# A change to a kernel

A Trainium2 kernel in raw Bass. Each change is traced through the code before it is run; then its result is given, and at the end why.

## The inputs

From the reference program:

~~~python
kernel_name = 'mk_metaformer_d2_conv_nchw256_r4_e6bd26'
~~~

The reference program's inputs, by name, type and shape:

~~~text
x: float32 [8, 64, 32, 32]
L0_conv_Wq: float32 [128, 64]
L0_conv_bq: float32 [128]
L0_conv_Wk: float32 [16, 64]
L0_conv_bk: float32 [16]
L0_conv_Wv: float32 [16, 64]
L0_conv_bv: float32 [16]
L0_conv_Wout: float32 [64, 128]
L0_conv_bout: float32 [64]
L0_ffn_Wr: float32 [64, 8]
L0_ffn_br: float32 [8]
L0_ffn_W1: float32 [8, 64, 128]
L0_ffn_b1: float32 [8, 128]
L0_ffn_W2: float32 [8, 128, 64]
L0_ffn_b2: float32 [8, 64]
L0_ffn_gamma: float32 [64]
L0_ffn_beta: float32 [64]
L1_conv_weight: float32 [64, 64, 3, 3]
L1_ffn_gate_w: float32 [64, 8]
L1_ffn_gate_b: float32 [8]
L1_ffn_W1: float32 [8, 64, 128]
L1_ffn_b1: float32 [8, 128]
L1_ffn_W2: float32 [8, 128, 64]
L1_ffn_b2: float32 [8, 64]
~~~

## The kernel

This version passes the check below. Parts that the changes do not touch are left out, as marked.

~~~python
from contextlib import ExitStack
import numpy as np
import concourse.bass as bass
from concourse import mybir
F32 = mybir.dt.float32
F32R = mybir.dt.float32r
I32 = mybir.dt.int32
ALU = mybir.AluOpType
ACT = mybir.ActivationFunctionType
X = mybir.AxisListType.X
B, C, H, W = 8, 64, 32, 32
S = H * W
P = 128
TILES = S // P
PAIRS = B // 2
HEADS, KD = 8, 16
E, F = 8, 128
UNITS = 4 * PAIRS
UT_ = 2
HALF = S // 2
TAPS = 9
CAPACITY = float(-(-B * S * 5 // (4 * E)))
LN_C_EPS, LN_T_EPS = 1e-6, 1e-5
K_ID, K_CEN, K_IC, K_HEAD, K_REV, K_PAIR, K_HL = 0, 128, 256, 512, 520, 528, 530
K_N = 532
def steps_of(eng, sem, base=0):
    return Steps(eng, sem, base)
class Steps:
    def __init__(self, eng, sem, base):
        self.eng, self.sem, self.base, self.n = eng, sem, base, 0
    def done(self, instruction):
        instruction.then_inc(self.sem, 1)
        self.n += 1
    def wait(self):
        self.eng.wait_ge(self.sem, self.base + self.n)
def ge(eng, sem, value):
    if not isinstance(value, int) or value > 0:
        eng.wait_ge(sem, value)
RING = (("f", 0, 0), ("f", 1, 0), ("f", 2, 0), ("a", 0, 2), ("f", 3, 0), ("f", 4, 0), ("a", 1, 2), ("f", 5, 0), ("f", 6, 0),
        ("f", 7, 0))
def turns():
    n = {}
    for b in range(-2, B):
        for layer, k, ahead in RING:
            if 0 <= b + ahead < B:
                n[layer, k, b + ahead] = len(n)
# ... lines 47 to 53 stand in the diff
        "b_gates_turned f_hidden3 f_hidden4 a_vT0+1 f_output5-1 a_vT1+1 f_output6-1 b_conv0+1 b_conv1+1 "
        "a_hidden1+2 b_to_tokens+1 a_output+2 f_output7-1 a_z_turned+2 f_output0 f_hidden5 f_output1 f_hidden6 "
        "f_hidden7 b_to_channels+1 f_bias"
    ).split(),
    vec=(
        "f_gated0 f_gated1 b_residual+1 b_centre+1 f_gated2 b_ss+1 a_sum+2 f_gated3 a_ss0+2 b_normalise+1 f_gated4 "
        "a_zn+2 a_residual+2 b_logits+1 a_centre+2 b_probs+1 a_ss1+2 b_first+1 b_second+1 b_weights+1 "
        "a_normalise+2 f_gated5 f_gated6 f_gated7"
    ).split(),
    act=(
        "a_select+2 b_channels f_gelu6-1 f_gelu7-1 b_exp a_square1+1 f_gelu0 f_gelu1 f_gelu2 a_hidden0+2 "
        "b_gates_out a_image0+1 a_image1+1 f_gelu3 f_gelu4 b_scale+1 a_hidden1+2 a_z_copy+2 b_square+1 f_result-1 "
        "a_square0+2 f_gelu5"
    ).split(),
)
ATTENTION_PLAN = dict(
    pool=(
        "qnorm3-2 rstd2_1-2 qnorm0-1 rstd2_2-2 qnorm1-1 rstd2_3-2 rstd1_0 rstd1_1 qnorm2-1 rstd2_0-1"
    ).split(),
    pe=(
        "queries2+1 kv_to_tokens+1 residual3 u_to_channels0 context+1 attend3 context_turned+1 q_to_channels0+1 "
        "u_to_channels1 context_out+1 centre0+2 set_outputs+2 centre1+2 residual0+1 set_fold+2 queries3+1 "
        "q_to_channels1+1 attend0+1 residual1+1 u_to_channels2 xn_to_channels0+2 attend1+1 xn_to_channels1+2 "
        "keys_values0+2 keys_values1+2 q_to_channels2+1 set_second-2 queries0+2 queries1+2 residual2+1 "
        "q_to_channels3+1 u_to_channels3 attend2+1"
    ).split(),
    vec=(
        "sum_squares2_0-2 set_bo-1 query_sum3-2 normalise2_0-2 key_max-1 query_max0-1 sum_squares2_1-2 "
        "query_max1-1 normalise2_1-2 query_sum0-1 set_layer1-2 sum_squares2_2-2 order_rows1 key_norm-1 "
        "pick_context-1 query_sum1-1 block_diagonal-1 sum_squares2_3-2 set_fold+2 normalise2_2-2 query_max2-1 "
# ... lines 84 to 108 left out
def pair_periods(name, parts):
    parts, plan = dict(parts), ATTENTION_PLAN[name]
    assert sorted(parts) == sorted(name for name, _ in parts_of(plan))
    for p in range(-MOST_AHEAD, PAIRS + MOST_AHEAD):
        period(p, p % 2, plan, parts,
               lambda name, p, ahead: p + ahead == 0 or 0 < p + ahead < PAIRS and not name.startswith("set_"))
def largest(vec, steps, p, n, vals, rev, m, eq, rank, q, onehot):
    wide = [p, n, E]
    steps.wait()
    steps.done(vec.tensor_reduce(m, vals, X, ALU.max))
    steps.wait()
    if n == 1:
        steps.done(vec.scalar_tensor_tensor(rank, vals, m, rev.unsqueeze(1), ALU.is_equal, ALU.mult))
    else:
        steps.done(vec.tensor_tensor(eq, vals, m.unsqueeze(2).broadcast_to(wide), ALU.is_equal))
        steps.wait()
        steps.done(vec.tensor_tensor(rank, eq, rev.unsqueeze(1).broadcast_to(wide), ALU.mult))
    steps.wait()
    steps.done(vec.tensor_reduce(q, rank, X, ALU.max))
    steps.wait()
    steps.done(vec.tensor_tensor(onehot, rank, q.unsqueeze(2).broadcast_to(wide), ALU.is_equal))
def without(vec, steps, rest, first, probs):
    steps.wait()
    steps.done(vec.scalar_tensor_tensor(rest, first, -2.0, probs, ALU.mult, ALU.add))
def build(nc, x, consts, wqb, bq2, wkv, bkv, wout, bout2, wr, br, w1a, b1a, w2ta, b2ta, gammab, betab,
          wconv, wcs, gw, gbb, w1b, b1b, w2b, b2b, selb, out):
    ctx = ExitStack()
    with ctx:
        def sb(name, shape, dt=F32):
            return ctx.enter_context(nc.sbuf_tensor(name, shape, dt))
# ... lines 139 to 153 left out
        BQ2 = sb("BQ2", [C, P])
        row0 = sb("row0", [P, 1])
        row0_64 = sb("row0_64", [P, 1])
        other = sb("other", [P, 1])
        row32 = sb("row32", [P, 1])
        WKV = sb("WKV", [P, C])
        BKV = sb("BKV", [C, 1])
        WOUT = sb("WOUT", [C, P])
        BOUT2 = sb("BOUT2", [C, C])
        WOC = sb("WOC", [P, P])
        WR = sb("WR", [P, E])
        BR = sb("BR", [E, E])
        W1stage = sb("W1stage", [P, E, F])
        W1A = sb("W1A", [P, E, F])
        B1A = sb("B1A", [F, E])
        HB = sb("HB", [F, 4, S])
        W2TA = HB[0:C, 0, :].rearrange("p (e f) -> p e f", f=F)
        W2A = sb("W2A", [F, E, C])
        B2TA = sb("B2TA", [C, E])
        B2A = sb("B2A", [E, 2, C])
        GAMMA = sb("GAMMA", [P, C])
        BETA = sb("BETA", [P, C])
        WCstage = W1stage[:, 0:5, :].rearrange("p a n -> p (a n)")[:, 0:TAPS * C].rearrange("p (t c) -> p t c", c=C)
        WC = sb("WC", [P, 3, 5, C], F32R)
        WCS = W1stage[:, 0:5, :].rearrange("p a n -> p (a n)")[:, 0:C * TAPS]
        CSCALE = sb("CSCALE", [P, 1])
        GWstage = sb("GWstage", [P, E])
        GW = sb("GW", [P, 2, E])
        GBB = sb("GBB", [P, TILES, E])
# ... lines 183 to 189 stand in the diff
        U = sb("U", [P, B, TILES, C])
        UT = sb("UT", [P, B, 4, P])
        USUM = sb("USUM", [P, B, 4])
        XR = T[:, :, :, :].rearrange("p (q i) t c -> p q (i t c)", i=2)
        SQ1 = sb("SQ1", [P, TILES, P])
        ss1 = sb("ss1", [P, 2 * TILES])
        var1 = sb("var1", [P, 2 * TILES])
# ... lines 197 to 203 stand in the diff
        r01 = sb("r01", [32, 2])
        KVT = sb("KVT", [P, TILES, C])
        Z = sb("Z", [32, HEADS, KD])
        BD = sb("BD", [P, 2, HEADS, KD])
        M = sb("M", [P, 2, 2, P])
        qmax = sb("qmax", [P, 32])
        QS = sb("QS", [P, 2, 512])
        qsum = sb("qsum", [P, 32])
        rqsum = sb("rqsum", [P, 2, 32])
        QT = sb("QT", [P, 2, 4, P])
        SQ2 = sb("SQ2", [P, 2, 4, C])
        ss2 = sb("ss2", [P, 2, 4])
        var2 = sb("var2", [P, 2, 4])
        rstd2 = sb("rstd2", [P, 2, 4])
        US = sb("US", [P, 2, 4, 2, C], F32R)
        BOR = US[0:C].rearrange("p k r a c -> p (k r a c)")[:, 0:256]
        pow_half = sb("pow_half", [P, 2 * TILES])
        u8 = sb("u8", [P, E])
        R = sb("R", [E, 32, E])
        RV = sb("RV", [E, 16, 1])
        Rq = sb("Rq", [E, 2, 1])
        vals = sb("vals", [E, 4])
        D2 = sb("D2", [E, B, 4])
        wdT = sb("wdT", [E, E])
        B2C = sb("B2C", [P, B])
        WI = sb("WI", [P, B, 4])
        IDX = sb("IDX", [1, B * 2], I32)
        gelu_table = sb("gelu_table", [E, 1])
        W1S = sb("W1S", [P, 2, F])
# ... lines 233 to 235 left out
        ZA, SQA, ZN, ZG = (tiles(XN[:, k // 2, (k % 2) * HALF:(k % 2 + 1) * HALF]) for k in range(4))
# ... lines 237 to 247 left out
        VP = sb("VP", [P, 2, H + 2, W + 2], F32R)
        CV = sb("CV", [P, HALF])
        TF = QT[:, :, :, :].rearrange("p k r (h c) -> p k r h c", c=C)
        sumB = sb("sumB", [P, TILES])
        XB = SQ1[:, :, 0:C]
        SQB = SQ1[:, :, C:P]
        ssB = sb("ssB", [P, TILES])
        varB = sb("varB", [P, TILES])
        rstdB = sb("rstdB", [P, TILES])
        EN = tiles(QS[:, 0, :])
        ET = sb("ET", [P, 2, HALF])
        G = sb("G", [P, 9, TILES, E])
        gv = sb("gv", [P, 4, TILES])
        gq = sb("gq", [P, 2, TILES])
        CW = sb("CW", [P, E * TILES])
        GT = sb("GT", [P, 2, P])
        SLOTS = [HB[:, k, :] for k in range(4)] + [XC[:, k, :] for k in range(2, 4)]
        HG = [[SLOTS[(E * b + e) % len(SLOTS)] for e in range(E)] for b in range(B)]
        ZC = QS[:, 1, :]
        OUT = W1stage[0:C, :, :].rearrange("p a n -> p (a n)")
        spread = nc.dram_tensor("spread", (B, E, S), F32).ap()
        ps = ctx.enter_context(nc.psum_tensor("ps", [P, 8, HALF], F32))
        s = {name: sem(name) for name in (
            "ld_const", "ld_x0", "ld_x1", "ld_x2", "ld_x3", "ld_att", "ld_ffn0", "ld_conv", "ld_ffn1", "memsets", "set_dve", "set_w2",
            "set_woc", "set_bo", "set_wocev", "set_w2ev", "set_b2ev", "set_fold", "set_folded",
            "x", "centred", "sq1", "ss1", "var1", "rstd1", "xn_tok", "xnT", "xn", "kv_ps", "kv", "kmax", "kexp",
            "rk", "kvT_ps", "kvT", "ctx", "z", "ctxT", "bd", "m_ps", "m",
            "q_ps", "qmax", "qsub", "qexp", "qsum", "rqsum", "qnorm", "qT_ps", "qT", "at_open", "att", "t_res", "sq2",
            "ss2", "var2", "rstd2", "u", "uT_ps", "uT",
            "router_dve", "router_pe", "router_act",
# ... lines 278 to 284 stand in the diff
        SA = ps[:, 0:2, :].rearrange("p a n -> p (a n)")
        Q_BANK, QT_BANK, AT_BANK, UT_BANK = (2, 3), 4, (5, 6), 7
        MEMSETS = 8
        A_BANK, B_BANK, ACC_BANK = 0, 1, (2, 7)
        H_BANKS = ((3, 4), (5, 6))
        HID = [ps[:, k[0]:k[1] + 1, :].rearrange("p a n -> p (a n)") for k in H_BANKS]
        TURN = turns()
        def image(tile, b):
# ... lines 293 to 300 stand in the diff
            sp.dma_start(K[:, :], consts).then_inc(s["ld_const"], 16)
            sp.dma_start(XR[:, 0, :], xp[0]).then_inc(s["ld_x0"], 16)
            for dst, src in ((WKV[:, :], wkv), (BKV[:, :], bkv), (WQB[:, :], wqb), (BQ2[:, :], bq2),
                             (WOUT[:, :], wout), (BOUT2[:, :], bout2), (BETA[:, :], betab)):
                sp.dma_start(dst, src).then_inc(s["ld_att"], 16)
            for p in range(1, PAIRS):
                for h in range(2):
                    sp.dma_start(XC[:, p, h * HALF:(h + 1) * HALF].rearrange("p (y x) -> p y x", x=W),
                                 xp[p].rearrange("p (y h x) -> p h y x", h=2, x=W)[:, h]).then_inc(s[f"ld_x{p}"], 16)
            for dst, src in ((WR[:, :], wr), (BR[:, :], br), (W1A[:, :, :], w1a), (B1A[:, :], b1a),
                             (W2TA[:, :, :], w2ta), (B2TA[:, :], b2ta), (GAMMA[:, :], gammab)):
                sp.dma_start(dst, src).then_inc(s["ld_ffn0"], 16)
            for dst, src in ((GWstage[:, :], gw), (GBB[:, :, :], gbb), (B1B[:, :], b1b),
# ... lines 314 to 322 stand in the diff
            def store(b):
                sp.wait_ge(s["f_out"], b + 1)
                sp.dma_start(out[b], OUT).then_inc(s["f_stored"], 16)
            for b in range(B):
                sp.wait_ge(s["b_cwt"], b + 1)
                sp.dma_start(spread[b].rearrange("e (t n) -> (e t) n", n=P), GT[0:E * TILES, b % 2, :]).then_inc(s["b_out"], 16)
                sp.wait_ge(s["b_out"], 16 * (b + 1))
# ... lines 330 to 335 stand in the diff
            sp.wait_ge(s["f_stored"], 16 * B)
        @block.gpsimd
        def _(pool):
# ... lines 339 to 345 stand in the diff
                pool.tensor_tensor(out_, var, pow_half[:, 0:n], ALU.pow).then_inc(s[rstd_sem], 1)
            def rstd1(h):
                def part(p, par):
                    cols = slice(h * TILES, (h + 1) * TILES)
                    rstd(var1[:, cols], rstd1_[:, cols], TILES, 2 * p + h + 1, "var1", "rstd1")
                return part
            def qnorm(g):
                def part(p, par):
                    n = 4 * p + g
                    pool.wait_ge(s["rqsum"], n + 1)
                    q = QS[:, n % 2, :].rearrange("p (g d) -> p g d", d=KD)
                    pool.tensor_tensor(q, q, rqsum[:, n % 2, :].unsqueeze(2).broadcast_to([P, 32, KD]), ALU.mult)\
                        .then_inc(s["qnorm"], 1)
                return part
            def rstd2_(g):
                def part(p, par):
                    n = 4 * p + g
                    rstd(var2[:, n % 2, :], rstd2[:, n % 2, :], 4, n + 1, "var2", "rstd2")
                return part
            pool.wait_ge(s["memsets"], 1)
            pair_periods("pool", [(f"rstd1_{h}", rstd1(h)) for h in range(2)]
                         + [(f"{name}{g}", part(g)) for g in range(4)
                            for name, part in (("qnorm", qnorm), ("rstd2_", rstd2_))])
            def a_rstd(k):
# ... lines 370 to 377 stand in the diff
            def centre(h):
                def part(p, par):
                    if p == 0:
                        pe.wait_ge(s["x"], h + 1)
                        pe.wait_ge(s["ld_const"], 16)
                    else:
                        pe.wait_ge(s[f"ld_x{p}"], 2 * 16)
                        pe.wait_ge(s[("bd", "m")[h]], p)
                    for t in range(4 * h, 4 * h + 4):
                        ins = mm(SA[:, t * P:(t + 1) * P], XC[:, p, t * P:(t + 1) * P], cen, start=True, stop=True)
                    ins.then_inc(s["centred"], 1)
                return part
            def xn_to_channels(h):
                def part(p, par):
                    pe.wait_ge(s["xn_tok"], 2 * p + h + 1)
                    for t in range(4 * h, 4 * h + 4):
                        ins = pe.transpose(SA[:, t * P:(t + 1) * P], XNT[:, t, :], ident)
                    ins.then_inc(s["xnT"], 1)
                return part
            def keys_values(h):
                def part(p, par):
                    pe.wait_ge(s["xn"], 2 * p + h + 1)
                    if p == 0:
                        pe.wait_ge(s["set_folded"], 2)
                    mm(ps[0:C, h, :], WKV[:, :], XN[:, p % 2, h * HALF:(h + 1) * HALF], start=True, stop=True)\
                        .then_inc(s["kv_ps"], 1)
                return part
            def kv_to_tokens(p, par):
                pe.wait_ge(s["kexp"], p + 1)
                for t in range(TILES):
                    ins = pe.transpose(SA[:, t * C:(t + 1) * C], KV[:, t * P:(t + 1) * P], ident[0:C, 0:C])
                ins.then_inc(s["kvT_ps"], 1)
            def context(p, par):
                pe.wait_ge(s["kvT"], p + 1)
                for t in range(TILES):
                    ins = mm(ps[0:32, 1, 0:32], KVT[:, t, 0:32], KVT[:, t, 32:64], start=(t == 0), stop=(t == TILES - 1))
                ins.then_inc(s["ctx"], 1)
            def context_turned(p, par):
                pe.wait_ge(s["z"], 2 * (p + 1))
                mm(ps[:, 0, 0:32], Z[:, :, :].rearrange("p h e -> p (h e)"), ident[0:32, 0:32], start=True, stop=True)\
                    .then_inc(s["ctxT"], 1)
            def context_out(p, par):
                pe.wait_ge(s["bd"], p + 1)
                if p == 0:
                    pe.wait_ge(s["set_wocev"], 1)
                    pe.wait_ge(s["set_dve"], SET_BO)
                    pe.wait_ge(s["memsets"], 3)
                mm(ps[:, 1, 0:2 * P], ones_r[:, :], BOR, start=True, stop=False, skip_group_check=True)
                for i in range(2):
                    ins = mm(ps[:, 1, i * P:(i + 1) * P], BD[:, i].rearrange("p h d -> p (h d)"), WOC[:, :],
                             start=False, stop=(i == 1), skip_group_check=True)
                ins.then_inc(s["m_ps"], 1)
            def queries(g):
                def part(p, par):
# ... lines 432 to 438 left out
                    for j in range(UT_):
                        t = g + 4 * j
                        ins = mm(q[:, j * 256:(j + 1) * 256], XN[:, p % 2, t * P:(t + 1) * P], WQB[:, :],
# ... lines 442 to 454 left out
            def residual(g):
                def part(p, par):
# ... lines 457 to 463 left out
                    for j in range(UT_):
                        t = g + 4 * j
                        both = a[:, j * 256:(j + 1) * 256].rearrange("p (i x c) -> p i x c", i=2, x=2)
                        mm(both[:, :, 0, :], XC[:, p, t * P:(t + 1) * P], ident, start=(j == 0), stop=False,
                           is_transpose=True, skip_group_check=True)
                        ins = mm(both[:, :, 1, :], XC[:, p, t * P:(t + 1) * P], cen, start=False, stop=False,
                                 skip_group_check=True)
                    ins.then_inc(s["at_open"], 1)
                return part
            def attend(g):
                def part(p, par):
# ... lines 475 to 478 left out
                    for r in range(4):
                        ins = mm(a[:, r * P:(r + 1) * P], QT[:, n % 2, r, :], M[:, p % 2, r % 2, :],
                                 start=False, stop=(r == 3), skip_group_check=True)
# ... lines 482 to 494 left out
            def set_fold(p, par):
                pe.wait_ge(s["set_dve"], SET_FOLD)
                pe.wait_ge(s["ld_att"], LD_ATT)
                mm(ps[:, 5, 0:256], FOLD, WQB[:, :], start=True, stop=True)
                mm(ps[:, 5, 256:256 + C], FOLD, WKV[:, :], start=True, stop=True).then_inc(s["set_fold"], 1)
            def set_outputs(p, par):
                pe.wait_ge(s["ld_const"], 16)
                pe.wait_ge(s["ld_att"], LD_ATT)
                mm(ps[:, 6, 0:P], WOUT[:, :], ic[0:C, 0:P], start=True, stop=True).then_inc(s["set_woc"], 1)
                mm(ps[0:C, 7, 0:P], BOUT2[:, :], ic[0:C, 0:P], start=True, stop=True).then_inc(s["set_bo"], 1)
            def set_second(p, par):
                pe.wait_ge(s["ld_ffn0"], LD_FFN0)
                pe.wait_ge(s["qsub"], UNITS)
                for e in range(E):
                    ins = mm(ps[:, Q_BANK[0], e * C:(e + 1) * C], W2TA[:, e, :], ic[0:C, C:P], start=True, stop=True)
                ins.then_inc(s["set_w2"], 1)
                mm(ps[0:E, Q_BANK[1], 0:C], B2TA[:, :], ic[0:C, C:P], start=True, stop=True).then_inc(s["set_w2"], 1)
# ... lines 512 to 523 left out
            rp.done(mm(r_ps[0:E, 0:E], u8[:, :], WR[:, :], start=True, stop=True))
            pe.wait_ge(s["router_dve"], RD_P1)
            rp.done(mm(r_ps[0:E, 0:E], ones[:, 0:E], R[:, 1, :], start=True, stop=True))
            pe.wait_ge(s["router_dve"], RD_D2)
            rp.done(mm(ps[:, UT_BANK, 0:4 * B], ones[:, :], D2[:, :, :].rearrange("p b k -> p (b k)"),
# ... lines 529 to 533 left out
            rp.done(mm(ps[:, UT_BANK, 0:B], B2A[:, :, :].rearrange("p h c -> p (h c)"), wdT[:, :], start=True, stop=True))
            def half(c):
                return slice(c * C, (c + 1) * C)
            def first_layer(layer, k, b, weights, tokens):
                n = TURN[layer, k, b]
                ge(pe, s["gelu"], n - 1)
                for c in range(2):
                    mm(ps[:, H_BANKS[n % 2][c], :], weights[half(c), :], tokens(half(c)),
# ... lines 542 to 547 left out
            def a_output(b, par):
                ge(pe, s["a_img"], 2 * b)
                for k in range(2):
                    pe.wait_ge(s["a_sel"], 4 * b + 2 * k + 2)
                    pe.wait_ge(s["gelu"], TURN["a", k, b] + 1)
                    for c in range(2):
                        ins = mm(ps[c * C:(c + 1) * C, A_BANK, :], W2S[:, k, :], HA[:, k, c * HALF:(c + 1) * HALF],
                                 start=(k == 0), stop=(k == 1), skip_group_check=True)
# ... lines 556 to 561 left out
            def a_vT(h):
                def part(b, par):
                    pe.wait_ge(s["a_vlo"], b + 1)
                    ge(pe, s["a_img"], 2 * b + h)
# ... lines 566 to 570 left out
            def b_conv(k):
                def part(b, par):
                    if k == 0:
                        pe.wait_ge(s["a_img"], 2 * b + 2)
                        ge(pe, s["b_cwt"], b)
                    for r in range(2 * k, 2 * k + 2):
                        for dx in range(3):
                            ins = mm(ps[:, B_BANK, :],
                                     WC[:, dx, 3 - r:5 - r, :].rearrange("p k c -> p (k c)"),
                                     VP[:, par, r:r + H - 1:2, dx:dx + W], start=(r == 0 and dx == 0),
                                     stop=(r == 3 and dx == 2), skip_group_check=True)
# ... lines 582 to 587 left out
                    ins = pe.transpose(ps[:, B_BANK, j * P:(j + 1) * P], CV[:, j * P:(j + 1) * P], ident)
                ins.then_inc(s["b_cvT"], 1)
            def b_to_channels(b, par):
                pe.wait_ge(s["b_en"], b + 1)
                for j in range(4):
                    ins = pe.transpose(ps[:, B_BANK, j * P:(j + 1) * P], EN[:, 2 * j:2 * j + 2, :].rearrange("p h c -> p (h c)"),
                                       ident)
                ins.then_inc(s["b_eT"], 1)
            def b_gates(b, par):
                pe.wait_ge(s["b_et"], b + 1)
                for j in range(4):
                    ins = mm(ps[:, B_BANK, j * 2 * E:(j + 1) * 2 * E], ET[:, par, j * P:(j + 1) * P],
                             GW[:, :, :].rearrange("p h e -> p (h e)"), start=True, stop=True)
                ins.then_inc(s["b_gate"], 1)
            def b_gates_turned(b, par):
                pe.wait_ge(s["b_top"], 16 * (b + 1))
                pe.transpose(ps[0:E * TILES, B_BANK, 0:P], CW[:, :], ident).then_inc(s["b_cwT"], 1)
            def acc(b):
                return ps[:, ACC_BANK[b % 2], :]
            def f_hidden(e):
                def part(b, par):
                    if e == 0:
                        pe.wait_ge(s["b_et"], b + 1)
                    first_layer("f", e, b, W1B[:, e, :], lambda rows: ET[rows, par, :])
                return part
            def f_start(b, par):
                pe.wait_ge(s["b_t"], b + 1)
                ge(pe, s["f_out"], b - 1)
                for j in range(4):
                    ins = mm(acc(b)[:, j * P:(j + 1) * P], TF[:, par, j].rearrange("p h c -> p (h c)"), ident,
# ... lines 618 to 628 stand in the diff
                    for c in range(2):
                        ins = mm(acc(b)[c * C:(c + 1) * C, :], W2B[:, e, :], HG[b][e][:, c * HALF:(c + 1) * HALF],
                                 start=False, stop=(e == E - 1), skip_group_check=True)
                    ins.then_inc(s["f_w2"], 1)
                return part
            pe.wait_ge(s["set_dve"], SET_F1)
            periods(PLAN["pe"], dict(
                [(f"f_hidden{e}", f_hidden(e)) for e in range(E)]
                    + [(f"a_hidden{k}", a_hidden(k)) for k in range(2)]
                    + [("a_output", a_output), ("a_z_turned", a_z_turned), ("a_vT0", a_vT(0)), ("a_vT1", a_vT(1)),
                       ("b_conv0", b_conv(0)), ("b_conv1", b_conv(1)), ("b_to_tokens", b_to_tokens), ("b_to_channels", b_to_channels),
                       ("b_gates", b_gates), ("b_gates_turned", b_gates_turned)]
                    + [("f_start", f_start), ("f_bias", f_bias)]
                    + [(f"f_output{e}", f_output(e)) for e in range(E)]))
        @block.vector
        def _(vec):
            vr = vec.tensor_reduce
            tt = vec.tensor_tensor
            st = steps_of(vec, s["set_dve"])
            def split(hi, lo, whole):
                st.done(vec.tensor_copy(hi, whole))
                st.wait()
                st.done(tt(lo, whole, f32(hi), ALU.subtract))
            def set_fold(p, par):
                vec.wait_ge(s["ld_const"], 16)
                st.done(vec.tensor_copy(ident_r[:, :], ident))
                st.done(tt(row0[:, :], ident[:, 0:1], ident[:, C:C + 1], ALU.add))
                st.wait()
                st.done(vec.tensor_scalar(row0_64[:, :], row0[:, :], -float(C), None, ALU.mult))
                st.done(vec.tensor_scalar(other[:, :], row0[:, :], -1.0, 1.0, ALU.mult, ALU.add))
                st.done(tt(FOLD, ident, cen, ALU.subtract))
                st.wait()
                st.done(vec.scalar_tensor_tensor(FOLD, FOLD, row0_64[:, 0:1], ident, ALU.mult, ALU.add))
                assert st.n == SET_FOLD
            def set_bo(p, par):
                st.done(tt(row32[:, :], ident[:, 0:1], ident[:, 32:33], ALU.add))
                vec.wait_ge(s["set_bo"], 1)
                vec.wait_ge(s["ld_att"], LD_ATT)
                st.done(vec.tensor_copy(BOB[:, C:P], ps[0:C, 7, C:P]))
                st.wait()
                st.done(vec.scalar_tensor_tensor(BOB[:, 0:C], BETA[0:C, :], row32[0:C, 0:1], ps[0:C, 7, 0:C],
                                                 ALU.mult, ALU.add))
                st.wait()
                view = BOR.rearrange("p (k n) -> p k n", n=P)
                both = BOB.unsqueeze(1).broadcast_to([C, 2, P])
                st.done(vec.tensor_copy(view, both))
                st.wait()
                st.done(tt(view[32:C], both[32:C], f32(view[32:C]), ALU.subtract))
                assert st.n == SET_BO
            def set_conv(p, par):
                vec.wait_ge(s["ld_conv"], 16)
                st.done(vec.tensor_scalar(WCstage, WCstage, 0.0, 2.0, ALU.is_gt, ALU.mult))
                st.wait()
                vec.wait_ge(s["memsets"], 6)
                st.done(vec.tensor_scalar(WC[:, :, 1:4, :], WCstage.rearrange("p (x y) c -> p x y c", x=3), -1.0, None,
                                          ALU.add))
                assert st.n == SET_SIGNS
                vec.wait_ge(s["ld_conv"], 32)
                st.done(vr(CSCALE[:, :], WCS, X, ALU.add, apply_absolute_value=True))
                st.wait()
                st.done(vec.tensor_scalar(CSCALE[:, :], CSCALE[:, :], 1.0 / (C * TAPS), None, ALU.mult))
                assert st.n == SET_CONV
            def set_layer1(p, par):
                vec.wait_ge(s["ld_ffn1"], LD_FFN1)
# ... lines 693 to 698 stand in the diff
                vec.tensor_scalar(var, ss, 1.0 / C, eps, ALU.mult, ALU.add).then_inc(s[var_sem], 1)
            def order_rows(h):
                def part(p, par):
                    if p > 0:
                        return
                    vec.wait_ge(s["ld_x0"], 16)
                    vec.tensor_copy(XC[:, p, h * HALF:(h + 1) * HALF].rearrange("p (y x) -> p y x", x=W),
                                    XR[:, p, :].rearrange("p (y h x) -> p h y x", h=2, x=W)[:, h])\
                        .then_inc(s["x"], 1)
                return part
            def sum_squares1(h):
                def part(p, par):
                    vec.wait_ge(s["sq1"], 2 * p + h + 1)
                    cols = slice(h * TILES, (h + 1) * TILES)
                    vr(ss1[:, cols], SQ1[:, 4 * h:4 * h + 4, :].rearrange("p t (b c) -> p (t b) c", b=2), X, ALU.add)\
                        .then_inc(s["ss1"], 1)
                    variance(ss1[:, cols], var1[:, cols], LN_C_EPS, 2 * p + h + 1, "ss1", "var1")
                return part
            def normalise1(h):
                def part(p, par):
                    vec.wait_ge(s["rstd1"], 2 * p + h + 1)
                    tt(XNT[:, 4 * h:4 * h + 4, :].rearrange("p t (b c) -> p (t b) c", b=2), tiles(ps[:, h, :]),
                       rstd1_[:, h * TILES:(h + 1) * TILES].unsqueeze(2).broadcast_to([P, TILES, C]), ALU.mult)\
                        .then_inc(s["xn_tok"], 1)
                return part
            def key_max(p, par):
                vec.wait_ge(s["kv"], 2 * p + 2)
                vr(nkmax[:, :], KV[0:32, :], X, ALU.max, negate=True).then_inc(s["kmax"], 1)
            def key_norm(p, par):
# ... lines 728 to 739 left out
            def block_diagonal(p, par):
                vec.wait_ge(s["ctxT"], p + 1)
                for i in range(2):
                    ins = tt(BD[:, i], ps[:, 0, i * KD:(i + 1) * KD].unsqueeze(1).broadcast_to([P, HEADS, KD]),
                             headmask.unsqueeze(2).broadcast_to([P, HEADS, KD]), ALU.mult)
                ins.then_inc(s["bd"], 1)
            def query_max(g):
                def part(p, par):
# ... lines 748 to 750 left out
                    ge(vec, s["qsub"], n)
# ... lines 752 to 755 left out
                    tt(QS[:, n % 2, :].rearrange("p (g d) -> p g d", d=KD), q,
                       qmax[:, :].unsqueeze(2).broadcast_to([P, 32, KD]), ALU.subtract).then_inc(s["qsub"], 1)
                return part
            def query_sum(g):
                def part(p, par):
                    n = 4 * p + g
                    vec.wait_ge(s["qexp"], n + 1)
                    ge(vec, s["rqsum"], n)
# ... lines 764 to 775 left out
            def normalise2(g):
                def part(p, par):
# ... lines 778 to 782 left out
                    tt(U[:, 2 * p:2 * p + 2, UT_ * g:UT_ * g + UT_, :], a[:, :, :, 1, :],
# ... lines 784 to 799 left out
            rd.done(vec.scalar_tensor_tensor(R[:, 0, :], ps[0:E, QT_BANK, 0:E], 1.0 / S, BR[:, :], ALU.mult, ALU.add))
            def softmax(src, dst, m, a_step):
                rd.wait()
# ... lines 803 to 805 left out
                rd.wait()
# ... lines 807 to 810 left out
            rd.done(vec.tensor_scalar(R[:, 3, :], ps[0:E, QT_BANK, 0:E], float(S), CAPACITY, ALU.mult, ALU.max))
            rd.done(vec.tensor_scalar(R[:, 5, :], ps[0:E, QT_BANK, 0:E], float(S), CAPACITY, ALU.mult, ALU.is_gt))
            rd.wait()
            rd.done(vec.reciprocal(R[:, 4, :], R[:, 3, :]))
            rd.wait()
            rd.done(vec.tensor_scalar(R[:, 4, :], R[:, 4, :], CAPACITY, -1.0, ALU.mult, ALU.add))
            rd.wait()
            rd.done(tt(R[:, 4, :], R[:, 4, :], R[:, 5, :], ALU.mult))
            rd.wait()
# ... lines 820 to 826 left out
            rd.wait()
            rd.done(tt(RV[:, 10], RV[:, 6], RV[:, 7], ALU.subtract))
# ... lines 829 to 831 left out
            rd.wait()
            rd.done(vec.reciprocal(vals[:, 0:1], RV[:, 9]))
            rd.wait()
            rd.done(tt(vals[:, 1:2], RV[:, 8], vals[:, 0:1], ALU.mult))
            rd.done(vec.tensor_scalar(vals[:, 2:4], Rq[:, :, 0], -1.0, float(E), ALU.mult, ALU.add))
            rd.wait()
            rd.done(tt(D2[:, :, :], vals[:, :].unsqueeze(1).broadcast_to([E, B, 4]),
# ... lines 839 to 841 left out
            rd.wait()
# ... lines 843 to 846 left out
            rd.wait()
# ... lines 848 to 861 left out
            def split_tokens(whole, parts, b, hi, lo, read):
                ge(vec, s[read], 2 * b)
                vec.tensor_copy(parts[:, :, 0, :], whole[:, :, :]).then_inc(s[hi], 1)
                vec.wait_ge(s[hi], b + 1)
                tt(parts[:, :, 1, :], whole[:, :, :], f32(parts[:, :, 0, :]), ALU.subtract).then_inc(s[lo], 1)
            def a_sum(b, par):
                vec.wait_ge(s["a_zT"], b + 1)
                tt(by_pairs(ZA), paired(ps[:, A_BANK, :]), by_pairs(image(U, b)), ALU.add).then_inc(s["a_z"], 1)
# ... lines 870 to 875 left out
            def a_zn(b, par):
                vec.wait_ge(s["a_rstd"], 2 * b + 1)
                tt(ZN[:, :, :], ZA[:, :, :], bcast(rstdA[:, :]), ALU.mult).then_inc(s["a_zn"], 1)
                vec.wait_ge(s["a_zn"], b + 1)
                tt(ZG, ZN, GAMMA[:, :].unsqueeze(1).broadcast_to([P, TILES, C]), ALU.mult).then_inc(s["a_zg"], 1)
            def a_residual(b, par):
                vec.wait_ge(s["a_zg"], b + 1)
                tt(TAS[par][:, :, :], image(T, b), ZG[:, :, :], ALU.add).then_inc(s["a_t"], 1)
# ... lines 884 to 889 left out
            def a_normalise(b, par):
                vec.wait_ge(s["a_rstd"], 2 * b + 2)
                tt(V[:, :, :], XA[:, :, :], bcast(rstdA[:, :]), ALU.mult).then_inc(s["a_v"], 1)
                vec.wait_ge(s["a_v"], b + 1)
                split_tokens(V, VS, b, "a_vhi", "a_vlo", "a_vT")
            def b_residual(b, par):
                vec.wait_ge(s["b_cvT"], b + 1)
                ge(vec, s["f_start"], b - 1)
                tt(TF[:, par], by_pairs(TAS[par][:, :, :]), paired(ps[:, B_BANK, :]), ALU.add).then_inc(s["b_t"], 1)
# ... lines 899 to 909 left out
            def b_normalise(b, par):
                vec.wait_ge(s["b_rstd"], b + 1)
                ge(vec, s["b_eT"], b)
                tt(EN[:, :, :], XB[:, :, :], bcast(rstdB[:, :]), ALU.mult).then_inc(s["b_en"], 1)
            def b_logits(b, par):
                vec.wait_ge(s["b_gate"], b + 1)
                steps = steps_of(vec, s["b_lg"], 3 * b)
                steps.done(tt(G[:, 0], ps[:, B_BANK, 0:TILES * E].rearrange("p (t e) -> p t e", e=E), GBB[:, :, :],
                              ALU.add))
                steps.wait()
                steps.done(vr(gv[:, 0, :], G[:, 0], X, ALU.max))
                steps.wait()
                steps.done(tt(G[:, 1], G[:, 0], gv[:, 0, :].unsqueeze(2).broadcast_to([P, TILES, E]), ALU.subtract))
            def b_probs(b, par):
                vec.wait_ge(s["b_exp"], b + 1)
                steps = steps_of(vec, s["b_top"], 16 * b)
                steps.done(vr(gv[:, 1, :], G[:, 1], X, ALU.add))
                steps.wait()
                steps.done(vec.reciprocal(gv[:, 2, :], gv[:, 1, :]))
                steps.wait()
                steps.done(tt(G[:, 2], G[:, 1], gv[:, 2, :].unsqueeze(2).broadcast_to([P, TILES, E]), ALU.mult))
            def b_first(b, par):
                steps = steps_of(vec, s["b_top"], 16 * b + 3)
                largest(vec, steps, P, TILES, G[:, 2], rev, gv[:, 3, :], G[:, 3], G[:, 4], gq[:, 0, :], G[:, 5])
                without(vec, steps, G[:, 6], G[:, 5], G[:, 2])
            def b_second(b, par):
                steps = steps_of(vec, s["b_top"], 16 * b + 9)
                largest(vec, steps, P, TILES, G[:, 6], rev, gv[:, 3, :], G[:, 3], G[:, 4], gq[:, 1, :], G[:, 7])
            def b_weights(b, par):
                steps = steps_of(vec, s["b_top"], 16 * b + 14)
                steps.wait()
                steps.done(tt(G[:, 8], G[:, 5], G[:, 7], ALU.add))
                steps.wait()
                ge(vec, s["b_cwT"], b)
                steps.done(tt(CW[:, :].rearrange("p (e h j) -> p j h e", h=2, j=4),
                              G[:, 8].rearrange("p (j h) e -> p j h e", h=2),
                              G[:, 2].rearrange("p (j h) e -> p j h e", h=2), ALU.mult))
            def f_gated(e):
                def part(b, par):
                    vec.wait_ge(s["gelu"], TURN["f", e, b] + 1)
                    vec.wait_ge(s[f"spread{e}"], 16 * (b + 1))
                    tt(HG[b][e], HG[b][e], GB[:, e, :], ALU.mult).then_inc(s["f_hg"], 1)
# ... lines 952 to 960 left out
        def _(act):
# ... lines 962 to 968 left out
            def channels1(h):
                def part(p, par):
# ... lines 971 to 973 left out
                    if p == 0:
                        act.wait_ge(s["set_dve"], SET_FOLD)
                    av(XN[:, p % 2, h * HALF:(h + 1) * HALF], ps[:, h, :], ACT.Identity, bias=row0[:, 0:1],
                       scale=other[:, 0:1]).then_inc(s["xn"], 1)
                return part
            def keys_values(h):
                def part(p, par):
                    act.wait_ge(s["kv_ps"], 2 * p + h + 1)
                    if p >= 1:
                        act.wait_ge(s["kvT_ps"], p)
                    av(KV[:, h * HALF:(h + 1) * HALF], ps[0:C, h, :], ACT.Identity, bias=BKV[:, 0:1])\
                        .then_inc(s["kv"], 1)
                return part
            def key_exp(p, par):
                act.wait_ge(s["kmax"], p + 1)
                av(KV[0:32, :], KV[0:32, :], ACT.Exp, bias=nkmax[:, 0:1], accum_out=ksum[:, 0:1])\
                    .then_inc(s["kexp"], 1)
            def tokens_kv(p, par):
                act.wait_ge(s["kvT_ps"], p + 1)
# ... lines 993 to 1063 left out
            def a_select(b, par):
                ge(act, s["a_z_ps"], b)
# ... lines 1066 to 1077 left out
                return part
            def a_z_copy(b, par):
                act.wait_ge(s["a_z_ps"], b + 1)
                act.wait_ge(s["router_dve"], RD_B2)
                bias = B2C[:, bass.ds(b, 1)]
                av(ZC, ps[:, A_BANK, :], ACT.Identity, bias=bias).then_inc(s["a_zc"], 1)
            def a_square(k):
                def part(b, par):
                    act.wait_ge(s[("a_z", "a_xc")[k]], b + 1)
                    av(SQA[:, :, :], (ZA, XA)[k][:, :, :], ACT.Square).then_inc(s["a_sq"], 1)
                return part
            def a_image(h):
                def part(b, par):
                    act.wait_ge(s["a_vT"], 2 * b + h + 1)
                    if h == 0:
                        ge(act, s["b_conv"], b - 1)
                    av(VP[:, par, h + 1:h + H:2, 1:W + 1],
                       ps[:, A_BANK, :].rearrange("p (y x) -> p y x", x=W), ACT.Copy).then_inc(s["a_img"], 1)
                return part
            def b_scale(b, par):
                act.wait_ge(s["b_conv"], b + 1)
                av(CV[:, :], ps[:, B_BANK, :], ACT.Copy, scale=CSCALE[:, 0:1]).then_inc(s["b_cv"], 1)
            def b_square(b, par):
                act.wait_ge(s["b_xc"], b + 1)
                av(SQB[:, :, :], XB[:, :, :], ACT.Square).then_inc(s["b_sq"], 1)
            def b_channels(b, par):
                act.wait_ge(s["b_eT"], b + 1)
                av(ET[:, par, :], ps[:, B_BANK, :], ACT.Copy).then_inc(s["b_et"], 1)
            def b_exp(b, par):
                act.wait_ge(s["b_lg"], 3 * b + 3)
# ... lines 1108 to 1114 stand in the diff
                    n = TURN["f", e, b]
                    act.wait_ge(s["h"], 2 * (n + 1))
                    ge(act, s["f_w2"], 8 * b + e + 1 - len(SLOTS))
                    av(HG[b][e], HID[n % 2], ACT.Gelu, bias=B1B[:, e:e + 1]).then_inc(s["gelu"], 1)
                return part
            def f_result(b, par):
                act.wait_ge(s["f_w2"], 8 * b + 8)
                ge(act, s["f_stored"], 16 * b)
                for h in range(2):
                    ins = av(OUT.rearrange("p (y h x) -> p h y x", h=2, x=W)[:, h],
                             ps[h * C:(h + 1) * C, ACC_BANK[b % 2], :].rearrange("p (y x) -> p y x", x=W), ACT.Copy)
                ins.then_inc(s["f_out"], 1)
            act.wait_ge(s["set_w2ev"], 1)
            act.wait_ge(s["router_dve"], RD_IDX)
            periods(PLAN["act"], dict(
                [(f"f_gelu{e}", f_gelu(e)) for e in range(E)]
                    + [("f_result", f_result), ("a_z_copy", a_z_copy)]
                    + [("a_select", a_select)]
                    + [(f"a_hidden{k}", a_gelu(k)) for k in range(2)]
                    + [("a_square0", a_square(0)), ("a_square1", a_square(1)), ("a_image0", a_image(0)),
                       ("a_image1", a_image(1)), ("b_scale", b_scale),
                       ("b_square", b_square), ("b_channels", b_channels),
                       ("b_exp", b_exp), ("b_gates_out", b_gates_out)]))
RD_U8, RD_MAX1, RD_P1 = 1, 3, 5
RD_MAX2 = 12
RD_DIFF = RD_MAX2 + 2 + 4 + 1 + 4 + 1
RD_D2 = RD_DIFF + 5
RD_WD = RD_D2 + 2
RD_IDX = RD_WD + 2
RD_WDT = RD_IDX + 1
# ... lines 1145 to 1164 left out
def kernel(**inputs):
# ... lines 1166 to 1187 left out
    arrays = dict(
        x=a["x"].reshape(B, C, S), consts=k, wqb=wqb, bq2=bq2, wkv=wkv, bkv=bkv, wout=a["L0_conv_Wout"],
# ... lines 1190 to 1196 left out
        w2b=a["L1_ffn_W2"].transpose(1, 0, 2), b2b=np.tile(a["L1_ffn_b2"], (4, 1)), selb=sel,
# ... lines 1198 to 1202 left out
    out = nc.dram_tensor("out", (B, C, S), F32, kind="ExternalOutput").ap()
# ... lines 1204 to 1206 left out
~~~

## The check

Each version is built for the chip and then run in the instruction-level simulator with its race detector on. The run must end, and the outputs must be finite and agree with the reference within bounds. A version can fail by a data race, a semaphore race, a deadlock, NaN or inf, wrong values, a read of memory that it has not written, or a refusal by the build. The simulator fills memory that was never written with NaN and refuses most reads of bytes that still belong to an earlier tile.

## Change 1, to the kernel above

~~~diff
--- before.py
+++ after.py
@@ -47,7 +47,7 @@
     return n
 PLAN = dict(
     pool=(
-        "b_rstd-1 a_rstd0 a_rstd1"
+        "b_rstd-1 b_rows-2 a_rstd0 a_rstd1"
     ).split(),
     pe=(
         "b_gates f_start f_output2-1 f_hidden0 f_hidden1 f_output3-1 f_output4-1 f_hidden2 a_hidden0+2 "
@@ -183,7 +183,9 @@
         W1B = sb("W1B", [P, E, F])
         B1B = sb("B1B", [F, E])
         W2B = sb("W2B", [F, E, C])
-        B2X = sb("B2X", [P, 4, P])
+        B2F = sb("B2F", [80, P])
+        B2R = sb("B2R", [80, P], F32R)
+        G3R = sb("G3R", [80, HALF], F32R)
         GB = sb("GB", [P, E, S])
         XC = sb("XC", [P, PAIRS, S])
         T = sb("T", [P, B, TILES, C])
@@ -197,7 +199,9 @@
         rstd1_ = sb("rstd1", [P, 2 * TILES])
         XNT = sb("XNT", [P, TILES, P])
         XN = sb("XN", [P, 2, S])
-        KV = sb("KV", [C, S])
+        KV_ = sb("KV", [P, S])
+        KV = KV_[0:C, :]
+        G3 = KV_[0:80, 0:HALF]
         nkmax = sb("nkmax", [32, 1])
         ksum = sb("ksum", [32, 1])
         rksum = sb("rksum", [32, 1])
@@ -278,7 +282,7 @@
             "a_sel", "a_z_ps", "a_zc", "a_zT", "a_z", "a_sq", "a_ss", "a_var", "a_rstd", "a_zn", "a_zg", "a_t",
             "a_sum", "a_xc", "a_v", "a_vhi", "a_vlo", "a_vT", "a_img",
             "b_conv", "b_cv", "b_cvT", "b_t", "b_sum", "b_xc", "b_sq", "b_ss", "b_var", "b_rstd", "b_en",
-            "b_eT", "b_et", "b_gate", "b_lg", "b_exp", "b_top", "b_cwT", "b_cwt", "b_out",
+            "b_eT", "b_et", "b_gate", "b_lg", "b_exp", "b_top", "b_cwT", "b_cwt", "b_out", "spread_rows", "b_g3",
             "h", "gelu", "f_hg", "f_start", "f_bias", "f_w2", "f_out", "f_stored",
         ) + tuple(f"spread{e}" for e in range(E))}
         block = ctx.enter_context(nc.Block())
@@ -293,8 +297,8 @@
             return tile[:, bass.ds(b, 1), :, :].rearrange("p a t c -> p (a t) c")
         def f32(ap):
             return ap.bitcast(F32)
-        SET_FOLD, SET_BO, SET_SIGNS, SET_CONV, SET_F1 = 6, 11, 13, 15, 17
-        LD_ATT, LD_FFN0, LD_FFN1 = 7 * 16, 7 * 16, 13 * 16
+        SET_FOLD, SET_BO, SET_SIGNS, SET_CONV, SET_F1 = 6, 11, 13, 15, 19
+        LD_ATT, LD_FFN0, LD_FFN1 = 7 * 16, 7 * 16, 11 * 16
         @block.sync
         def _(sp):
             xp = x.rearrange("(q i) c n -> q (i c) n", i=2)
@@ -314,9 +318,10 @@
                              (W1B[:, :, :], w1b), (W2B[:, :, :], w2b)):
                 sp.dma_start(dst, src).then_inc(s["ld_ffn1"], 16)
             sp.wait_ge(s["memsets"], MEMSETS)
-            for h in range(2):
-                for j in range(4):
-                    sp.dma_start(B2X[4 * h + j:E * TILES:TILES, j, h * C:(h + 1) * C], b2b[0:E, :]).then_inc(s["ld_ffn1"], 16)
+            for group in range(3):
+                for h in range(2):
+                    row = 32 * group + E * h
+                    sp.dma_start(B2F[row:row + E, h * C:(h + 1) * C], b2b[0:E, :]).then_inc(s["ld_ffn1"], 16)
             for dst, src, step, sig in ((WCstage, wconv, 0, "ld_conv"), (WCS, wcs, SET_SIGNS, "ld_conv")):
                 ge(sp, s["set_dve"], step)
                 sp.dma_start(dst, src).then_inc(s[sig], 16)
@@ -330,6 +335,11 @@
                 for e in range(E):
                     ge(sp, s["f_hg"], 8 * (b - 1) + e + 1)
                     sp.dma_start(GB[:, e, :], spread[b, e:e + 1, :].broadcast_to([P, S])).then_inc(s[f"spread{e}"], 16)
+                sp.wait_ge(s["b_g3"], 2 * b + 1)
+                for group in range(3):
+                    for h in range(2):
+                        row = 32 * group + E * h
+                        sp.dma_start(G3[row:row + E, :], spread[b, :, h * HALF:(h + 1) * HALF]).then_inc(s["spread_rows"], 16)
                 if b > 0:
                     store(b - 1)
             store(B - 1)
@@ -339,7 +349,7 @@
             for tile, value in ((pow_half[:, :], -0.5), (ones[:, :], 1.0), (f32(ones_r[:, :]), 1.0 / HEADS),
                                 (GW[:, :, :], 0.0),
                                 (f32(VP[:, :, :, :]), 0.0), (f32(WC[:, :, :, :]), 0.0), (GT[:, :, :], 0.0),
-                                (B2X[:, :, :], 0.0)):
+                                (B2F[:, :], 0.0)):
                 pool.memset(tile, value).then_inc(s["memsets"], 1)
             def rstd(var, out_, n, k, var_sem, rstd_sem):
                 pool.wait_ge(s[var_sem], k)
@@ -370,8 +380,17 @@
                 return lambda b, par: rstd(varA[:, :], rstdA[:, :], TILES, 2 * b + k + 1, "a_var", "a_rstd")
             def b_rstd(b, par):
                 rstd(varB[:, :], rstdB[:, :], TILES, b + 1, "b_var", "b_rstd")
+            def b_rows(b, par):
+                pool.wait_ge(s["spread_rows"], 6 * 16 * (b + 1))
+                ge(pool, s["f_bias"], b)
+                pool.tensor_copy(G3R[:, :], G3).then_inc(s["b_g3"], 1)
+                pool.wait_ge(s["b_g3"], 2 * b + 2)
+                pool.tensor_tensor(G3R[32:48, :], G3[32:48, :], f32(G3R[32:48, :]), ALU.subtract).then_inc(s["b_g3"], 1)
+            pool.wait_ge(s["kvT_ps"], PAIRS)
+            pool.wait_ge(s["kmax"], PAIRS)
+            pool.memset(G3, 0.0).then_inc(s["b_g3"], 1)
             periods(PLAN["pool"], dict(
-                [("a_rstd0", a_rstd(0)), ("a_rstd1", a_rstd(1)), ("b_rstd", b_rstd)]))
+                [("a_rstd0", a_rstd(0)), ("a_rstd1", a_rstd(1)), ("b_rstd", b_rstd), ("b_rows", b_rows)]))
         @block.tensor
         def _(pe):
             mm = pe.matmul
@@ -618,11 +637,8 @@
                              start=(j == 0), stop=False, is_transpose=True, skip_group_check=True)
                 ins.then_inc(s["f_start"], 1)
             def f_bias(b, par):
-                pe.wait_ge(s["b_cwt"], b + 1)
-                for j in range(4):
-                    ins = mm(acc(b)[:, j * P:(j + 1) * P], B2X[:, j, :], GT[:, par, :], start=False, stop=False,
-                             skip_group_check=True)
-                ins.then_inc(s["f_bias"], 1)
+                pe.wait_ge(s["b_g3"], 2 * b + 3)
+                mm(acc(b), B2R[:, :], G3R[:, :], start=False, stop=False, skip_group_check=True).then_inc(s["f_bias"], 1)
             def f_output(e):
                 def part(b, par):
                     pe.wait_ge(s["f_hg"], 8 * b + e + 1)
@@ -693,6 +709,10 @@
                 vec.wait_ge(s["memsets"], 4)
                 for h in range(2):
                     st.done(vec.tensor_copy(GW[h * C:(h + 1) * C, h, :], GWstage[h * C:(h + 1) * C, :]))
+                vec.wait_ge(s["memsets"], MEMSETS)
+                st.done(vec.tensor_copy(B2R[:, :], B2F[:, :]))
+                st.wait()
+                st.done(tt(B2R[64:80, :], B2F[64:80, :], f32(B2R[64:80, :]), ALU.subtract))
                 assert st.n == SET_F1, st.n
             def variance(ss, var, eps, k, ss_sem, var_sem):
                 vec.wait_ge(s[ss_sem], k)
@@ -1108,7 +1128,7 @@
                 av(G[:, 1], G[:, 1], ACT.Exp).then_inc(s["b_exp"], 1)
             def b_gates_out(b, par):
                 act.wait_ge(s["b_cwT"], b + 1)
-                ge(act, s["f_bias"], b - 1)
+                ge(act, s["b_out"], 16 * (b - 1))
                 av(GT[0:E * TILES, par, :], ps[0:E * TILES, B_BANK, 0:P], ACT.Copy).then_inc(s["b_cwt"], 1)
             def f_gelu(e):
                 def part(b, par):
~~~

### Trace

1. The hunks in order.
- Pool plan gains `b_rows-2`.
- `B2X` is replaced by `B2F` (fp32), `B2R` and `G3R` (F32R), 80 partitions each.
- `KV` becomes a view of the 128-partition `KV_`; `G3` is `KV_[0:80, 0:HALF]`.
- New semaphores `spread_rows`, `b_g3`.
- `SET_F1` 17 to 19, `LD_FFN1` 13·16 to 11·16.
- Eight DMAs into `B2X` become six into `B2F`.
- SP: a wait on `b_g3` and six DMAs from `spread[b]` into `G3`.
- The memset of `B2X` becomes one of `B2F`.
- Pool: `b_rows`, and a memset of `G3` before the periods.
- `f_bias`: one matmul `B2R`, `G3R`, waiting on `b_g3` in place of `b_cwt`.
- `set_layer1`: a copy and a subtract into `B2R`.
- `b_gates_out` waits on `b_out` in place of `f_bias`.

2. Constants. `ld_ffn1` counts `GWstage, GBB, B1B, W1B, W2B`, five DMAs, plus the bias loads: 5 + 8 = 13 before, 5 + 6 = 11 now. `set_layer1` gains two `st.done`, 17 + 2 = 19. The memset list still has eight entries, `B2F` last, equal to `MEMSETS`.

3. `B2F` and `B2R`. Rows are 32·group + 8h: 0, 8, 32, 40, 64, 72; the last ends at 80. SP waits `memsets >= 8` before the loads, and `set_layer1` begins with `vec.wait_ge(s["ld_ffn1"], LD_FFN1)`. Every byte of `B2F` is written by the memset, so the copy reads nothing unwritten. `st.wait()` stands between the copy and the subtract. Both inputs of the subtract start at partition 64, one quadrant. PE reads `B2R` only after `pe.wait_ge(s["set_dve"], SET_F1)`.

4. Is `G3` zeroed while attention still uses `KV`? `KV` is read by PE in `kv_to_tokens` (increments `kvT_ps`) and by DVE in `key_max` (`kmax`); the pool waits for both to reach 4. ACT writes it in `keys_values` and `key_exp`: `kv_to_tokens` of pair 3 waits `kexp >= 4`, `key_exp` waits `kmax >= 4`, and `key_max` waits `kv >= 8`. All of these precede `kvT_ps = 4`, so the memset follows every printed access.

5. Counting `b_g3`. The memset gives 1. `b_rows(0)`: copy 2, wait for 2, subtract 3. `b_rows(3)`: copy 8, wait for 8, subtract 9. `b_rows(7)`: 16, then 17. PE waits 2b + 3: 3, 9, 17, the subtract of the same image. SP waits 2b + 1: 1 (memset), 7 (subtract of image 2), 15. So the loads into `G3` follow the last read of the previous image. All increments come from the pool, and the copy of image b + 1 lies behind `spread_rows`, which lies behind SP's wait for the subtract of b.

6. Can loads of different images fill the `spread_rows` count? The Trainium skill, "DMA: Bandwidth & Descriptors", warns that DMAs in flight on one semaphore can meet a partial wait early. The pool waits 96, 192, up to 768, the full count of all DMAs issued; image b + 1's six are issued only after `b_g3 >= 2b + 3`, which comes after that wait. The six destinations are disjoint rows. The read of `spread[b]` follows `sp.wait_ge(s["b_out"], 16 * (b + 1))`.

7. `G3R` reuse. `ge(pool, s["f_bias"], b)` holds the copy of image b until the matmul of b − 1 has completed, the increment being on that matmul. For b = 0 no earlier reader exists. The copy covers all 80 rows, with rows 16–31 and 48–63 zero from the memset.

8. `GT` reuse. The old reader `f_bias` is gone; the remaining reader is the DMA into `spread`. `b_gates_out(b)` overwrites slot b % 2, last read by the DMA of b − 2, complete at `b_out = 16(b − 1)`: b = 2 waits 16, b = 7 waits 96. Is that value ambiguous? SP waits for each store's full 16 before it goes on, so one is in flight at a time. The `b_cwt` wait that left `f_bias` still exists for PE as `ge(pe, s["b_cwt"], b)` in `b_conv`.

9. Cycles. `period` is left out; by the guard `0 <= b + ahead < B` in `turns`, a suffix is added to the period. Pool order then runs `b_rstd(k+1)`, `b_rows(k)`, `a_rstd0(k+2)`, `a_rstd1(k+2)`, with `b_rstd(0)` and `a_rstd(0..1)` earlier. `b_rows(k)` needs `b_cwt >= k+1` and SP's waits `f_hg >= 8(k−1)+e+1`, up to 8k. In DVE period k − 1, `f_gated7(k−1)` is last, behind `b_normalise(k)` and `a_normalise(k+1)`, which need `b_rstd(k)` and `a_rstd(k+1)`, both before `b_rows(k)`. `b_rstd(k+1)` needs `b_ss+1` in DVE period k, whose inputs on PE (`b_conv`, `b_to_tokens+1`) stand before `f_bias` in period k. So `b_rows(k)` runs, then `a_rstd0(k+2)` frees `a_zn+2`.

10. What SP now issues later. `store(b−1)` and image b's row loads wait for `b_rows(b−1)`; `f_result(b)` waits `f_stored >= 16b`, which is `store(b−1)`, behind `b_rows(b−1)`. PE's `f_bias(k)` is last in its period and needs `b_rows(k)`, which by step 9 depends on nothing after it. At k = 7 `b_rows(7)` needs `f_hg >= 56` and `f_bias >= 7`, both from period 6. No cycle appears.

11. Values. `CW` columns are (e h j), so `GT` row 8e + 4h + j holds 128 tokens, and `spread[b, e, (4h + j)·128 + n]` receives it. `G3` row 8h + e, column j·128 + n is the gate of expert e for half h. `B2F` row 8h + e holds `b2b[e]` in columns h·64 onward, so `acc` partition 64h + c, column j·128 + n gains Σe b2[e, c]·gate, the old sum. Group 0 is hi·hi, group 1 bias hi × gate lo (rows 32–47), group 2 bias lo × gate hi (rows 64–79); only lo·lo is dropped.

12. The matmul. Contraction 80, 128 output partitions, 512 fp32 columns, one bank; both operands F32R from partition 0, the pairing `WC`, `VP` uses. `f_start` opens the bank with `start=(j == 0)` and writes all four column blocks, so `start=False` accumulates; the Trainium skill, "TensorE: Matmul & The Clock Gate", states that matmuls start and end in program order, which places it before the last `f_output` and its `f_w2` increment.

13. Pool operands. All are SBUF. The subtract covers partitions 32–47, one Q7 core's range, both inputs at 32, after a wait on the copy. Whether GpSimd may compute into an F32R output the Trainium skill does not say; the F32R writes printed elsewhere come from DVE and ACT. This stays an open risk, with no printed line against it. SBUF grows by 0.5 + 0.5 + 2 − 2 = 1 KiB per partition; `KV_` keeps its row size.

14. Weighing. No fault follows from the printed lines. The riskiest new access is the reload of `G3` over rows the pool reads, closed by `sp.wait_ge(s["b_g3"], 2 * b + 1)`. A refusal of the pool's F32R writes or of the extra KiB remains possible. The version is expected to pass.

Verdict before the run: it passes the check (chance of passing: 71 in 100).

### Result

The version failed with a data race.

~~~text
RaceCondition: Serialization hazard (Pool instruction with Q7 core 0 reading SBUF partitions 32-47 then Pool instruction with Q7 core 2 reading SBUF partitions 32-47): the earlier instruction is Pool instruction #62 and engine Pool is only synchronized with Pool instructions through #61 when the current instruction issues; two Q7 cores both reading, or both writing, the same 16 SBUF partitions at the same time can corrupt data and hang the Pool engine (seen on trn2 hardware). Make the Pool engine wait for the earlier instruction's completion before it issues the current one.
Earlier instruction:
I-415 :  PL TensorTensor wait:S[b_g3]>=2 out=[dt.float32r@G3R_set+16384:[[512, 16], [1, 512]]] in=[dt.float32@KV_set+32768:[[1024, 16], [1, 512]], dt.float32@G3R_set+16384:[[512, 16], [1, 512]]] op=AluOpType.subtract  update:S[b_g3]++1
Current instruction:
I-417 :  PL TensorTensor wait:S[a_var]>=5 out=[dt.float32@rstdA_set:[[8, 128], [1, 8]]] in=[dt.float32@varA_set:[[8, 128], [1, 8]], dt.float32@pow_half_set:[[16, 128], [1, 8]]] op=AluOpType.pow  update:S[a_rstd]++1
~~~

## Trying a fix

The message pairs Pool instruction #62, the `subtract` of `b_rows` on `G3R[32:48, :]` (its `S[b_g3]>=2` makes it image 0), with the later `pow` of `a_rstd0` (`S[a_var]>=5`, image 2). Q7 cores are counted from the operand's start partition: the subtract, starting at 32, reads partitions 32-47 with core 0; the `pow`, starting at 0, reads them with core 2. The wait for `2 * b + 2` covers only the copy, #61, and the `a_var` wait says nothing of the subtract. The added subtract on 32-47 sets this off. The Pool engine must wait for its completion before any next instruction. One wait at the end of `b_rows` covers every follower; waits in each rstd would repeat it. The other printed Pool operands start at partition 0.

~~~diff
--- before.py
+++ after.py
@@ -387,4 +387,5 @@
                 pool.wait_ge(s["b_g3"], 2 * b + 2)
                 pool.tensor_tensor(G3R[32:48, :], G3[32:48, :], f32(G3R[32:48, :]), ALU.subtract).then_inc(s["b_g3"], 1)
+                pool.wait_ge(s["b_g3"], 2 * b + 3)
             pool.wait_ge(s["kvT_ps"], PAIRS)
             pool.wait_ge(s["kmax"], PAIRS)
~~~

The memset gives 1 and each image adds 2, so `2 * b + 3` is exactly the subtract's own increment. The Pool engine therefore reaches `a_rstd0` only after core 0 has finished. The wait needs nothing beyond an instruction already issued, so it adds no cycle, no count and no space. What remains is a later fault that the early stop hid, such as a race on the reloaded `G3` or a value error in the split sum; neither follows from the printed lines. Chance of passing: 87 in 100.

The patched version passed the check.

The run confirms that the wait closes the reported race and that no other fault follows under this check; it was not run on a chip. The patch is a cure and keeps the whole change. It gives up the overlap of the subtract with the Pool instruction after it. That matters for images 0 to 5, which `a_rstd0` follows; after image 6, `b_rows(7)` was already held through `spread_rows`. No other printed place needs mending.

## Why change 1 failed

The deciding rule comes from the message: two Q7 cores must not both read, or both write, the same 16 SBUF partitions at once, even when the operands lie in different tensors. The Trainium skill, "GPSIMD Engine Reference", agrees that consecutive Pool instructions are no barrier between cores.

Before the change, the printed Pool operands all start at partition 0, which likely kept each range of partitions on one core. The message reports corruption and hangs on trn2 hardware.

The trace in hindsight. Step 13 went wrong: "The subtract covers partitions 32–47, one Q7 core's range, both inputs at 32, after a wait on the copy." It checked the instruction before the subtract and not the one after. It took one core's range as safe, assuming that the range stays with the core that serves it in full-width instructions.

Step 9 had already written the order `b_rows(k)`, `a_rstd0(k+2)` but used it only to look for cycles. Step 14 therefore wrote "No fault follows from the printed lines.", which the run refutes, and named the wrong access as the riskiest.

The counts in steps 2, 5, 6 and 8 and the 1 KiB of step 13 recount correctly. The Pool's F32R writes, which step 13 left open as a risk, remain in the patched version, and the check accepts them.

To carry over. When a change adds a Pool compute instruction, count the Q7 cores from the start partition of each operand and compare them with those of the Pool instructions before and after it. Where two different cores would both read, or both write, the same 16 SBUF partitions, the Pool engine must wait for the earlier instruction's completion before it issues the later one, even where they touch different tensors.
